# A change to a kernel

A Trainium2 kernel in raw Bass. Each change is traced through the code before it is run; then its result is given, and at the end why.

## The inputs

The reference program's inputs, by name, type and shape:

~~~text
x: float32 [4096, 128]
adj: float32 [4096, 4096]
L0_gnn_h0: float32 [4096, 128]
L0_gnn_a: float32 [256, 1]
L0_gnn_temp: float32 [5]
L1_gnn_weight: float32 [128, 128]
L1_gnn_bias: float32 [128]
L2_gnn_gcn_w: float32 [128, 128]
L2_gnn_gcn_b: float32 [128]
L2_gnn_ln_g: float32 [128]
L2_gnn_ln_b: float32 [128]
L2_gnn_w_in: float32 [128, 512]
L2_gnn_conv_w: float32 [256, 4]
L2_gnn_conv_b: float32 [256]
L2_gnn_w_xp: float32 [256, 40]
L2_gnn_w_dt: float32 [8, 256]
L2_gnn_b_dt: float32 [256]
L2_gnn_A_log: float32 [256, 16]
L2_gnn_D_skip: float32 [256]
L2_gnn_w_out: float32 [256, 128]
L3_gnn_W: float32 [128, 128]
L3_gnn_B: float32 [128]
~~~

## The kernel

This version passes the check below. Parts that the changes do not touch are left out, as marked.

~~~python
from contextlib import ExitStack
import concourse.bass as bass
from concourse import mybir
ALU = mybir.AluOpType
ACT = mybir.ActivationFunctionType
AX_X = mybir.AxisListType.X
F32, BF16, F16 = mybir.dt.float32, mybir.dt.bfloat16, mybir.dt.float16
F8, U8, I32 = mybir.dt.float8e4, mybir.dt.uint8, mybir.dt.int32
RMAX = bass.bass_isa.ReduceOp.max
P = 128
N = 4096
D = 128
NT = N // P
BANK = 512
COLS = D + 3
ALPHA = 0.2
THRESH = 1e-6
EPS = 1e-5
SUMSCALE = 16384.0
HALFMAX = 30000.0
ROWNORM = 11.32
SPREAD = 14.0
DI = 256
NH = DI // P
DS = 16
DTR = 8
KC = 4
T = 1024
NCH = N // T
TB = T // BANK
TPC = T // P
class Chain:
    def __init__(self, eng, sem):
        self.eng, self.sem, self.start, self.per = eng, sem, 0, None
    def begin(self, idx=0, per=None):
        self.idx, self.k = idx, 0
        self.per = self.per if per is None else per
    def mark(self, ins):
        self.k += 1
        ins.then_inc(self.sem, 1)
        return self.k
    def need(self, k):
        at = self.start + k
        if self.per is not None:
            at = at + self.idx * self.per
        self.eng.wait_ge(self.sem, at)
    def __call__(self, ins):
        self.need(self.mark(ins))
        return ins
    def end(self, tiles=1):
        if self.per is None:
            self.per = self.k
        assert self.per * tiles == self.k
    def close(self, n=1):
        self.start += n * self.per
        self.per = None
def build(nc, A, out):
    ctx = ExitStack()
    with ctx:
        ctx.enter_context(nc.allow_non_contiguous_dma(reason="a few small vectors go to one element a partition"))
        sb = lambda n, s, d: ctx.enter_context(nc.sbuf_tensor(n, s, d))
        sem = lambda n: ctx.enter_context(nc.semaphore(n))
# ... lines 63 to 70 left out
        s1r = sb("s1r", [P, 2, N], BF16)
# ... lines 72 to 74 left out
        idf = sb("idf", [P, P], F32)
# ... lines 76 to 101 left out
        EE = sb("EE", [P, 2, NT], F32)
# ... lines 103 to 125 left out
        mv = sb("mv", [P, 2], F32)
        bn8 = sb("bn8", [P, TPC, 6], F32)
        mv8 = sb("mv8", [P, TPC, 2], F32)
        rstd8 = sb("rstd8", [P, TPC], F32)
        nb8 = sb("nb8", [P, TPC], F32)
        rstd = sb("rstd", [P, 2], F32)
        xTt = sb("xTt", [P, 2, P], F32)
        state = sb("state", [P, NH * DS], F32)
        xn = sb("xn", [P, 2, D], F32)
        flag = sb("flag", [P, 1], I32)
# ... lines 136 to 140 left out
        PS = ctx.enter_context(nc.psum_tensor("PS", [P, 8, BANK], F32))
        stS = nc.dram_tensor("scratch_s1T", [NT, P, N], U8).ap()
        stM = nc.dram_tensor("scratch_mT", [NT, P, N], U8).ap()
        f2d = nc.dram_tensor("scratch_f2", [1, N], F32).ap()
        bcd = nc.dram_tensor("scratch_bc", [2 * DS, N], F32).ap()
# ... lines 146 to 148 left out
        h0_rows = A["L0_gnn_h0"].rearrange("(t p) d -> t p d", p=P)
        out_rows = out.rearrange("(t p) d -> t p d", p=P)
        S = {n: sem(n) for n in (
            "pad", "s_f2d", "s_flag", "s_x", "s_w", "s_id", "s_tr0", "s_xT", "s_f", "s_fc", "s_col", "s_red", "s_ex", "s_exd", "s_y0", "s_y0a", "s_init",
            "v_chain", "t_chain", "a_chain", "g_chain", "p_w",
            "adj0", "adj1", "a_s1", "a_adjT", "a_adjE", "a_s1Tp", "a_s1E", "a_s2", "a_prod", "a_ta", "a_tail", "a_feat", "a_low", "a_spl", "a_stS0", "a_stS1", "a_stM0", "a_stM1",
            "b_ldS0", "b_ldS1", "b_ldM0", "b_ldM1", "b_h0", "b_h1", "b_s2", "b_prod", "b_ta", "b_var", "b_std", "b_x1", "b_xTp", "b_xTe", "b_y", "b_hi", "b_tail", "b_low", "b_cp",
            "c_ldM0", "c_ldM1", "c_prod", "c_ta", "c_var", "c_std", "c_x", "c_xTp", "c_xTe", "c_y", "c_hi", "c_low", "c_cp",
            "d_ldM0", "d_ldM1", "d_prod", "d_ta", "d_var", "d_std", "d_x", "d_xTp", "d_xTe",
            "m_x", "m_u", "m_z", "m_sz", "m_dbc", "m_dbcE", "m_dt", "m_sp", "m_dtu", "m_dtE", "m_dts", "m_dtc", "m_bcS", "m_B0", "m_B1", "m_B2", "m_B3", "m_C0", "m_C1", "m_C2", "m_C3", "m_r",
            "m_dA", "m_dBu", "m_h", "m_st", "m_hC", "m_y", "m_yg", "m_yo", "m_o", "m_var", "m_std", "m_x3", "m_out", "m_s0")}
        S.update({"g_" + n: sem("g_" + n) for n in ("bar", "in", "adj", "ask", "did", "rows", "tr", "trE", "prod", "end",
                                                    "hx", "hT", "hE", "px", "pT", "pE", "py", "fin", "std", "out")})
        def passed(eng):
            eng.sem_inc(S["pad"], 1)
        def rows(ap):
            return ap.rearrange("p a n -> p (a n)").bitcast(F32)[:, 0:4 * T].rearrange("p (k t) -> p k t", t=T)
        u4, dt4 = rows(y1b[:, :, :]), rows(y2b[:, :, :])
        dtu4 = feat[:, :, :].rearrange("p t d -> p (t d)").rearrange("p (k t) -> p k t", t=T)
        sz4 = y1[:, :, :].rearrange("p t d -> p (t d)")[:, 0:8 * T].bitcast(F32).rearrange("p (k t) -> p k t", t=T)
        tmp = rows(s1r[:, :, :])
        lnw, ex = tmp[:, 0:2, :], tmp[:, 2:4, :]
        yg = s1T[:, :, :].rearrange("p a n -> p (a n)").bitcast(F32).rearrange("p (k t) -> p k t", t=T)
        dbcs = tmp[0:DTR + 2 * DS, 0, :]
        zt = ex[:, 0, :].rearrange("p (t d) -> p t d", d=D)
        zo = ex[:, 1, :].rearrange("p (t d) -> p t d", d=D)
        BC = adjt[:, :, :].rearrange("p a n -> p (a n)").rearrange("p (s k t) -> p s k t", k=2, t=T)
        NB = 4
# ... lines 177 to 179 left out
        NHC = len(hC)
        PER = NH * DS
        CR = {"m_h": 2, "m_dBu": NB, "m_hC": NB, "m_st": 4, "m_y": NHC, "m_yg": 2 * NH, "m_o": 2, "m_yo": 2, "m_x3": 2,
              "m_bcS": 16, "m_out": 32}
        def sums_at(h):
            return 0
        def decay(i):
            return bank2(TB + TB * (i % 2))
        FRONT = 6
        PE_AHEAD = {8: range(8), 10: range(8, 16), 12: range(16, 18), 14: range(18, 20), 16: range(20, 22), 18: [22], 20: [23], 26: [24], 28: [25]}
        ACT_AHEAD = {11: [0], 13: [1], 15: [2], 17: [3], 19: [4], 21: [5], 23: [6], 24: [7, 8], 25: [9, 10], 26: [11, 12], 28: [13], 30: [14]}
        DVE_AHEAD = {30: [0]}
        SYNC_AHEAD = 23
        PE_D = {10: range(16), 12: range(16, 20), 14: range(20, 22), 16: range(22, 24), 24: range(24, 26)}
        ACT_D = {10: range(2), 12: range(2, 4), 14: [4], 16: [5, 6], 18: [7, 8], 20: [9, 10], 22: [11, 12], 26: [13, 14]}
        DVE_D = {28: [0]}
        SYNC_D = {18: [0]}
        EARLY = 8
        assert min(*PE_AHEAD, *ACT_AHEAD, *DVE_AHEAD) >= EARLY
        def halves(ap, a):
            if isinstance(a, int):
                return ap[:, NH * (a % 2):NH * (a % 2) + NH, :]
            return ap[:, bass.ds((a & 1) * NH, NH), :]
        def half(ap, a, h):
            if isinstance(a, int):
                return ap[:, NH * (a % 2) + h, :]
            return ap[:, bass.ds((a & 1) * NH + h, 1), :].rearrange("p o t -> p (o t)")
        def chunks(eng, ahead, parts, steps, tail, c0):
            for k in range(parts if c0 else 0):
                ahead(k, c0, 0)
            steps(c0, 0, 0, EARLY, True)
            def chunk(c, a, more):
                steps(c, a, EARLY, PER, more)
                tail(c, a, more, lambda *hooks: steps(c + 1, a + 1, 0, EARLY, True, *hooks) if more else None)
            with eng.Fori(0, NCH - 1) as a:
                chunk(a + c0 if c0 else a, a, True)
            chunk(c0 + NCH - 1, NCH - 1, False)
        def between(parts, f):
            def part(ks):
                return lambda: [f(k) for k in ks]
            return {it: part(ks) for it, ks in parts.items()}
        def bank2(b):
            return PS[:, b:b + TB, :].rearrange("p b n -> p (b n)")
        skip = h0t
        def skips(v):
            for h in range(NH):
                v.tensor_scalar(skip[:, h, :], idf[:], dskip[:, h:h + 1], None, ALU.mult).then_inc(S["m_s0"], 1)
        def mamba_sync(q, c0, part=None):
            def ahead(k, c, a):
                q.wait_ge(S["m_dbcE"], c + 1)
                passed(q)
                q.dma_start(bcd[:, bass.ds(a * T, T)], dbcs[DTR:DTR + 2 * DS, :]).then_inc(S["m_bcS"], 16)
            def steps(c, a, lo, hi, more):
                if lo == 0:
                    q.wait_ge(S["m_bcS"], c * 16 + (CR["m_bcS"] + 16))
                for i in range(lo, hi):
                    n = i % DS
                    q.wait_ge(S["m_dBu"], c * PER + (CR["m_dBu"] + i + 1 - NB))
                    passed(q)
                    q.dma_start(BC[:, i % NB, 0, :], bcd[n:n + 1, bass.ds(a * T, T)].rearrange("o t -> (o t)").partition_broadcast(P)).then_inc(S[f"m_B{i % NB}"], 16)
                    q.wait_ge(S["m_hC"], c * PER + (CR["m_hC"] + i + 1 - NB))
                    passed(q)
                    q.dma_start(BC[:, i % NB, 1, :], bcd[DS + n:DS + n + 1, bass.ds(a * T, T)].rearrange("o t -> (o t)").partition_broadcast(P)).then_inc(S[f"m_C{i % NB}"], 16)
                    if more and i == SYNC_AHEAD:
                        ahead(0, c + 1, a + 1)
            def tail(c, a, more, early):
                early()
                if not c0:
                    q.wait_ge(S["m_x3"], c + (CR["m_x3"] + 1))
                    passed(q)
                    q.dma_start(out.rearrange("(t p) d -> p t d", p=P)[:, bass.ds(a * TPC, TPC), :], zo).then_inc(S["m_out"], 16)
            if part is not None:
                return ahead(part, 0, 0)
            chunks(q, ahead, 1, steps, tail, c0)
        def mamba_pe(p, c0, part=None):
            if c0 or part == 0:
                p.wait_ge(S["m_s0"], 8 if c0 else 4)
                p.wait_ge(S["d_xTe"], TPC)
            front = lambda h: FRONT if part is None else FRONT - TB + TB * h
            def ahead(k, c, a):
                u_, b = halves(u4, a), k % TB
                if k < 16:
                    h, b, tap = k // 8, k // KC % TB, k % KC
                    if k == 0:
                        p.wait_ge(S["m_o"], c + (CR["m_o"] - 1))
                        p.wait_ge(S["m_dtc"], c * NH)
                    elif k == 8 and part is None:
                        p.wait_ge(S["m_u"], c * NH + 1)
                    ins = p.matmul(PS[:, front(h) + b, :], wtap[:, tap, h * P:(h + 1) * P], h2T[:, bass.ds(a * T + (b * BANK + tap), BANK)], start=(tap == 0), stop=(tap == KC - 1))
                    if k % 8 == 7:
                        ins.then_inc(S["m_x"], 1)
                elif k < 20:
                    h = k // TB % NH
                    if k == 16:
                        p.wait_ge(S["m_u"], c * NH + NH)
                    elif k == 18 and part is None:
                        p.wait_ge(S["m_sz"], c * NH + 1)
                    ins = p.matmul(PS[:, front(h) + b, :], win[:, DI + h * P:DI + (h + 1) * P], h2T[:, bass.ds(a * T + (b * BANK + KC - 1), BANK)], start=True, stop=True)
                    if b == TB - 1:
                        ins.then_inc(S["m_z"], 1)
                elif k < 22:
                    if b == 0:
                        p.wait_ge(S["m_sz"], c * NH + NH)
                    for h in range(NH):
                        ins = p.matmul(PS[0:DTR + 2 * DS, front(0) + b, :], wxp[:, h, :], half(u4, a, h)[:, b * BANK:(b + 1) * BANK], start=(h == 0), stop=(h == NH - 1))
                    if b == TB - 1:
                        ins.then_inc(S["m_dbc"], 1)
                elif k >= 24:
                    h = k - 24
                    p.wait_ge(S["m_sp"], c * NH + NH)
                    if h == 0 or part is not None:
                        p.wait_ge(S["m_dtE"], c * NH + NH)
                    else:
                        p.wait_ge(S["m_dtc"], c * NH + h)
                    passed(p)
                    terms = (half(dt4, a, h), lnw[:, h, :], half(dtu4, a, h), ex[:, h, :])
                    for b in range(TB):
                        for n, term in enumerate(terms):
                            ins = p.matmul(PS[:, front(h) + b, :], idf[:], term[:, b * BANK:(b + 1) * BANK], start=(n == 0), stop=(n == 3))
                    ins.then_inc(S["m_dts"], 1)
                else:
                    h = k - 22
                    if h == 0:
                        p.wait_ge(S["m_dbcE"], c + 1)
                    elif part is None:
                        p.wait_ge(S["m_dtE"], c * NH + h)
                    for b in range(TB):
                        ins = p.matmul(PS[:, front(h) + b, :], wdt[:, h * P:(h + 1) * P], dbcs[0:DTR, b * BANK:(b + 1) * BANK], start=True, stop=True)
                    ins.then_inc(S["m_dt"], 1)
            def steps(c, a, lo, hi, more):
                for i in range(lo, hi):
                    if more:
                        for k in PE_AHEAD.get(i, ()):
                            ahead(k, c + 1, a + 1)
                    h, n = i // DS, i % DS
                    if n == 0:
                        p.wait_ge(S["m_yg"], c * NH + (CR["m_yg"] + h))
                        passed(p)
                        for b in range(TB):
                            p.matmul(PS[:, sums_at(h) + b, :], skip[:, h, :], half(u4, a, h)[:, b * BANK:(b + 1) * BANK], start=True, stop=False)
                    p.wait_ge(S["m_hC"], c * PER + (CR["m_hC"] + i + 1))
                    for b in range(TB):
                        ins = p.matmul(PS[:, sums_at(h) + b, :], idf[:], hC[i % NHC][:, b * BANK:(b + 1) * BANK], start=False, stop=(n == DS - 1))
                    ins.then_inc(S["m_y"], 1)
            def tail(c, a, more, early):
                p.wait_ge(S["m_dtc"], c * NH + (2 * NH if more else NH))
                p.wait_ge(S["m_yg"], c * NH + (CR["m_yg"] + NH))
                passed(p)
                for t in range(TPC):
                    for h in range(NH):
                        ins = p.matmul(PS[:, FRONT + t // 4, t % 4 * D:t % 4 * D + D], yg[:, h, t * P:(t + 1) * P], wout[:, h, :], start=(h == 0), stop=(h == NH - 1))
                ins.then_inc(S["m_yo"], 1)
                early()
            if part is not None:
                return ahead(part, 0, 0)
            chunks(p, ahead, 26, steps, tail, c0)
        def mamba_scalar(s, ch, c0, part=None):
            front = [bank2(FRONT if part is None else FRONT - TB + TB * h) for h in range(NH)]
            def ahead(k, c, a):
                if k < 2:
                    if k == 0:
                        s.wait_ge(S["m_yg"], c * NH + (CR["m_yg"] - NH))
                    s.wait_ge(S["m_x"], c * NH + k + 1)
                    passed(s)
                    s.activation(half(u4, a, k), front[k], ACT.Silu, bias=convb[:, k:k + 1]).then_inc(S["m_u"], 1)
                elif k < 4:
                    h = k - 2
                    s.wait_ge(S["m_z"], c * NH + h + 1)
                    s.wait_ge(S["m_yo"], c + (CR["m_yo"] - 1))
                    passed(s)
                    s.activation(half(sz4, a, h), front[h], ACT.Silu).then_inc(S["m_sz"], 1)
                elif k == 4:
                    s.wait_ge(S["m_dbc"], c + 1)
                    s.wait_ge(S["m_dts"], c * NH)
                    s.wait_ge(S["m_bcS"], c * 16 + CR["m_bcS"])
                    s.activation(dbcs, front[0][0:DTR + 2 * DS, :], ACT.Copy).then_inc(S["m_dbcE"], 1)
                elif k < 7:
                    h = k - 5
                    if h == 0:
                        ch.begin(a, 4 * NH)
                        s.wait_ge(S["m_x3"], c + (CR["m_x3"] - 1))
                        if not c0:
                            s.wait_ge(S["m_out"], c * 16 + (CR["m_out"] - 16))
                    s.wait_ge(S["m_dt"], c * NH + h + 1)
                    ch(s.activation(ex[:, h, :], front[h], ACT.Abs, bias=bdt[:, h:h + 1]))
                    passed(s)
                    s.activation(half(dt4, a, h), front[h], ACT.Relu, bias=bdt[:, h:h + 1]).then_inc(S["m_dtE"], 1)
                elif k >= 13:
                    h = k - 13
                    s.wait_ge(S["m_dts"], c * NH + h + 1)
                    passed(s)
                    s.activation(half(dt4, a, h), front[h], ACT.Copy).then_inc(S["m_dtc"], 1)
                else:
                    j, h = (k - 7) // NH, (k - 7) % NH
                    w = half(dtu4, a, h)
                    if j == 0:
                        ch(s.activation(ex[:, h, :], ex[:, h, :], ACT.Exp, scale=-1.0))
                    elif j == 1:
                        passed(s)
                        ch(s.activation(w, ex[:, h, :], ACT.Identity, bias=1.0))
                    else:
                        if h == 0:
                            s.wait_ge(S["m_dt"], c * NH + NH)
                            s.wait_ge(S["m_bcS"], c * 16 + (CR["m_bcS"] + 16))
                        passed(s)
                        ch(s.activation(lnw[:, h, :], w, ACT.Ln))
                        passed(s)
                        s.activation(w, w, ACT.Identity, bias=1.0, scale=-1.0).then_inc(S["m_sp"], 1)
                        if h == NH - 1:
                            ch.end()
            def steps(c, a, lo, hi, more, hooks={}):
                for i in range(lo, hi):
                    h, n = i // DS, i % DS
                    if i == 0:
                        s.wait_ge(S["m_dtu"], c + 1)
                    s.wait_ge(S["m_h"], c * PER + (i + 1))
                    passed(s)
                    s.activation(decay(i), half(dt4, a, h), ACT.Exp, scale=Aneg[:, h, n:n + 1]).then_inc(S["m_dA"], 1)
                    if more:
                        for k in ACT_AHEAD.get(i, ()):
                            ahead(k, c + 1, a + 1)
                    if i in hooks:
                        hooks[i]()
            def tail(c, a, more, early):
                def root():
                    s.wait_ge(S["m_var"], c + 1)
                    if c0:
                        s.activation(rstd8[:], mv8[:, :, 1], ACT.Sqrt, bias=sc[:, 12:13]).then_inc(S["m_std"], 1)
                    else:
                        s.activation(rstd8[:], mv8[:, :, 1], ACT.Sqrt, bias=sc[:, 28:29], scale=1.0 + EPS).then_inc(S["m_std"], 1)
                def scaled():
                    s.wait_ge(S["m_r"], c + 1)
                    if not c0:
                        s.wait_ge(S["m_out"], c * 16 + (CR["m_out"] - 16))
                    passed(s)
                    for t in range(TPC):
                        dst = xs[:, bass.ds(a * TPC + t, 1), :].rearrange("p o d -> p (o d)") if c0 else zo[:, t, :]
                        ins = s.activation(dst, zt[:, t, :], ACT.Identity, scale=rstd8[:, t:t + 1], bias=nb8[:, t:t + 1])
                    ins.then_inc(S["m_x3"], 1)
                if more:
                    early({6: root, 7: scaled})
                else:
                    root()
                    scaled()
            if part is not None:
                return ahead(part, 0, 0)
            if not c0:
                s.wait_ge(S["d_xTe"], NT)
            chunks(s, ahead, 15, steps, tail, c0)
            ch.close(NCH)
        def mamba_gpsimd(g, c0):
            def steps(c, a, lo, hi, more):
                g.wait_ge(S["m_dtu"], c + 1)
                for i in range(lo, hi):
                    h, n = i // DS, i % DS
                    g.wait_ge(S[f"m_B{i % NB}"], c * (16 * PER // NB) + 16 * (i // NB + 1))
                    g.wait_ge(S["m_h"], c * PER + (i + 1))
                    g.wait_ge(S["m_hC"], c * PER + (CR["m_hC"] + i - 2))
                    passed(g)
                    g.tensor_tensor(dBu[:, i % 2, :], half(dtu4, a, h), BC[:, i % NB, 0, :], ALU.mult).then_inc(S["m_dBu"], 1)
            chunks(g, None, 0, steps, lambda c, a, more, early: early(), c0)
        def mamba_vector(v, ct, c0, part=None):
            def ahead(k, c, a):
                v.wait_ge(S["m_dtc"], c * NH + NH)
                v.tensor_tensor(halves(dtu4, a), halves(dt4, a), halves(u4, a), ALU.mult).then_inc(S["m_dtu"], 1)
            def gated(c, a, h):
                v.wait_ge(S["m_yo"], c + CR["m_yo"])
                v.wait_ge(S["m_y"], c * PER + (CR["m_y"] + DS * (h + 1)))
                v.tensor_tensor(yg[:, h, :], bank2(sums_at(h)), half(sz4, a, h), ALU.mult).then_inc(S["m_yg"], 1)
            def steps(c, a, lo, hi, more, hooks={}):
                def readout(i):
                    h, n = i // DS, i % DS
                    v.wait_ge(S["m_h"], c * PER + (CR["m_h"] + i + 1))
                    v.tensor_copy(state[:, i:i + 1], hh[:, i % 4, T - 1:T]).then_inc(S["m_st"], 1)
                    v.wait_ge(S[f"m_C{i % NB}"], c * (16 * PER // NB) + 16 * (i // NB + 1))
                    v.wait_ge(S["m_y"], c * PER + (i + 1))
                    v.tensor_tensor(hC[i % NHC], hh[:, i % 4, :], BC[:, i % NB, 1, :], ALU.mult).then_inc(S["m_hC"], 1)
                for i in range(lo, hi):
                    v.wait_ge(S["m_dA"], c * PER + i + 1)
                    v.wait_ge(S["m_dBu"], c * PER + (CR["m_dBu"] + i + 1))
                    v.wait_ge(S["m_st"], c * PER + (i + 1))
                    v.wait_ge(S["m_hC"], c * PER + (CR["m_hC"] + i - 3))
                    v.tensor_tensor_scan(hh[:, i % 4, :], decay(i), dBu[:, i % 2, :], state[:, i:i + 1], ALU.mult, ALU.add).then_inc(S["m_h"], 1)
                    if i > lo:
                        readout(i - 1)
                    if more:
                        for k in DVE_AHEAD.get(i, ()):
                            ahead(k, c + 1, a + 1)
                    if i == DS + 1:
                        gated(c, a, 0)
                    if i in hooks:
                        hooks[i]()
                readout(hi - 1)
            def tail(c, a, more, early):
                def norms():
                    ct.begin(a, 3)
                    r = xs[:, bass.ds(a * TPC, TPC), :]
                    v.wait_ge(S["m_yo"], c + (CR["m_yo"] + 1))
                    ct(v.tensor_tensor(zt, PS[:, FRONT:FRONT + TB, :].rearrange("p b (t d) -> p (b t) d", d=D), r, ALU.add))
                    v.sem_inc(S["m_o"], 1)
                    for t in range(TPC):
                        ins = v.bn_stats(bn8[:, t, :], zt[:, t, :])
                    ct(ins)
                    passed(v)
                    for t in range(TPC):
                        ins = v.bn_aggr(mv8[:, t, :], bn8[:, t, :])
                    ins.then_inc(S["m_var"], 1)
                def roots():
                    v.wait_ge(S["m_std"], c + 1)
                    ct(v.reciprocal(rstd8[:], rstd8[:]))
                    v.scalar_tensor_tensor(out=nb8[:], in0=mv8[:, :, 0], scalar=-1.0, in1=rstd8[:], op0=ALU.mult, op1=ALU.mult).then_inc(S["m_r"], 1)
                    ct.end()
                if more:
                    early({1: lambda: gated(c, a, NH - 1), 4: norms, 6: roots})
                else:
                    gated(c, a, NH - 1)
                    norms()
                    roots()
            if part is not None:
                return ahead(part, 0, 0)
            chunks(v, ahead, 1, steps, tail, c0)
            ct.close(NCH)
        A0, A1 = adjt[:, 0, :], adjt[:, 1, :]
        GT = s1r[:, :, :].rearrange("p a n -> p (a n)").bitcast(F32)
        KEYS1, KEYS2, CONV, GCN, DIST = range(5)
        ASKS = [2, 2, 1, 1, 3]
        RHS = [xs, feat, feat, feat, feat]
        STEPS = [17, 14, 7, 6, 9]
        NEG = -9000000000000000.0
        def if_general(eng, body):
            eng.wait_ge(S["s_flag"], 1)
            r = eng.value_load(flag[0:1, 0:1])
            with eng.If(r > 0):
                eng.drain().then_inc(S["g_bar"], 1)
                eng.wait_ge(S["g_bar"], 5)
                body(eng)
        def general_sync(q):
            q.dma_start(xs[:, :, :], A["x"].rearrange("(t p) d -> p t d", p=P)).then_inc(S["g_in"], 16)
            q.dma_start(f2row[:, 0:N], f2d[0].partition_broadcast(P)).then_inc(S["g_in"], 16)
            q.dma_start(W3[:], A["L3_gnn_W"]).then_inc(S["g_in"], 16)
            q.dma_start(b3row[:], A["L3_gnn_B"].partition_broadcast(P)).then_inc(S["g_in"], 16)
            for m in range(5):
                if m == DIST:
                    mamba_sync(q, NCH)
                    q.wait_ge(S["m_dBu"], CR["m_dBu"] + 2 * NCH * PER)
                    q.wait_ge(S["m_hC"], CR["m_hC"] + 2 * NCH * PER)
                with q.Fori(0, NT) as it:
                    q.wait_ge(S["g_end"], it + (1 + m * NT))
                    passed(q)
# ... lines 529 to 536 left out
        def general_pe(p):
            def product(m):
                with p.Fori(0, NT) as it:
                    p.wait_ge(S["g_rows"], it + (1 + m * NT))
                    for g in range(8):
                        if g >= 2:
                            p.wait_ge(S["g_trE"], it * 8 + (8 * m * NT + g - 1))
                        for k in range(4):
                            j = 4 * g + k
                            src = A0 if m in (CONV, GCN) else A1
                            ins = p.transpose(PS[:, 4 + g % 2, k * P:(k + 1) * P], src[:, j * P:(j + 1) * P], idf[:])
                        ins.then_inc(S["g_tr"], 1)
                    p.wait_ge(S["g_trE"], it * 8 + (8 * m * NT + 8))
# ... lines 550 to 552 left out
                    if m == GCN:
                        p.wait_ge(S["g_hx"], it + 1)
                        p.transpose(PS[:, 6, 0:P], xn[:, 0, :], idf[:]).then_inc(S["g_hT"], 1)
            def project(k, W):
                with p.Fori(0, NT) as t:
                    p.wait_ge(S["g_px"], t + (1 + k * NT))
                    p.transpose(PS[:, 4, 0:P], xn[:, 0, :], idf[:]).then_inc(S["g_pT"], 1)
                    p.wait_ge(S["g_pE"], t + (1 + k * NT))
                    p.matmul(PS[:, 5, 0:D], xTt[:, 0, :], W[:], start=True, stop=True).then_inc(S["g_py"], 1)
            product(KEYS1)
            product(KEYS2)
# ... lines 564 to 571 left out
        def general_scalar(s, ch):
            def product(m):
                with s.Fori(0, NT) as it:
                    asks = [sum(ASKS[:m]) * NT]
                    def asked():
                        asks[0] += 1
                        s.wait_ge(S["g_ask"], it * ASKS[m] + asks[0])
# ... lines 579 to 589 left out
                    for g in range(8):
                        s.wait_ge(S["g_tr"], it * 8 + (8 * m * NT + g + 1))
                        s.activation(GT[:, g * BANK:(g + 1) * BANK], PS[:, 4 + g % 2, :], ACT.Copy).then_inc(S["g_trE"], 1)
                    if m != KEYS1:
                        asked()
# ... lines 595 to 598 left out
            def project(k):
                with s.Fori(0, NT) as t:
                    s.wait_ge(S["g_pT"], t + (1 + k * NT))
                    s.activation(xTt[:, 0, :], PS[:, 4, 0:P], ACT.Copy).then_inc(S["g_pE"], 1)
# ... lines 603 to 613 left out
        def general_gpsimd(g):
            mamba_gpsimd(g, NCH)
# ... lines 616 to 624 left out
                    def ask(ins):
                        asks[0] += 1
                        ins.then_inc(S["g_ask"], 1)
                        v.wait_ge(S["g_did"], it * ASKS[m] + (base + asks[0]))
# ... lines 629 to 757 left out
        def _(q):
# ... lines 759 to 784 left out
            def step(it, par, static):
                if static is None or static < NT - 2:
                    q.wait_ge(S["a_adjE"], 4 * (it + 1))
                    q.wait_ge(S["a_s1"], it + 1)
                    passed(q)
                    q.dma_start(adjt[:, par, :], adj_rows[bass.ds(it + 2, 1)].rearrange("o p n -> (o p) n")).then_inc(S[f"adj{par}"], 16)
                q.wait_ge(S["a_s1E"], 4 * (it + 1))
                passed(q)
                q.dma_start(stS[bass.ds(it, 1)].rearrange("o p n -> (o p) n"), s1T[:, par, :].bitcast(U8)).then_inc(S[f"a_stS{par}"], 16)
                q.dma_start(stM[bass.ds(it, 1)].rearrange("o p n -> (o p) n"), mT[:, par, :].bitcast(U8)).then_inc(S[f"a_stM{par}"], 16)
# ... lines 795 to 823 left out
                def step(it, par, static):
                    if static == 0:
                        q.wait_ge(S[prev + "_prod"], NT)
                    elif static != 1:
                        q.wait_ge(S[st + "_prod"], it - 1)
                    passed(q)
                    q.dma_start(mT[:, par, :].bitcast(U8), stM[bass.ds(it, 1)].rearrange("o p n -> (o p) n")).then_inc(S[f"{st}_ldM{par}"], 16)
                tiles(q, step, at=between(SYNC_D, lambda k: mamba_sync(q, 0, k)) if st == "d" else {})
            mamba_sync(q, 0)
            q.wait_ge(S["m_out"], CR["m_out"] + 16 * NCH)
            q.wait_ge(S["s_f2d"], 16)
            if_general(q, general_sync)
        @block.tensor
        def _(p):
# ... lines 838 to 855 left out
            p.wait_ge(S["p_w"], 1)
            p.matmul(PS[:, 1, 0:2 * D], ones[:], tb[:, 0:2 * D], start=True, stop=True).then_inc(S["s_f"], 1)
            def step(it, par, static):
                new, old = static is None or static < NT, static is None or static >= 1
                op = 1 - par
                if new:
                    p.wait_ge(S[f"adj{par}"], 16 * (it // 2 + 1) if static is not None else 16 * (it - par) // 2 + 16)
                for g in range(4):
                    if new:
# ... lines 865 to 921 left out
            def turn(st, t, par):
                p.wait_ge(S[st + "_x1" if st == "b" else st + "_x"], t + 1)
                if st == "d" and t is not None:
                    p.wait_ge(S["d_xTe"], t)
                bank = 2 if st == "d" else 4
                p.transpose(PS[:, bank, 0:P], xn[:, par, :], idf[:]).then_inc(S[st + "_xTp"], 1)
            def project(st, W, t, par):
                if W is not None:
                    p.wait_ge(S[st + "_xTe"], t + 1)
                    p.wait_ge(S[st + "_low"], t)
                    p.matmul(PS[:, 5, 0:D], xTt[:, par, :], W[:], start=True, stop=True).then_inc(S[st + "_y"], 1)
            tiles(p, step, lag=2)
            for st, W, y, prev in (("c", Wg, y1, "b"), ("d", None, y2, "c")):
# ... lines 935 to 955 left out
        def _(g):
            g.memset(idf[:], 0.0).then_inc(S["s_id"], 1)
            g.memset(idb[:], 0.0).then_inc(S["s_id"], 1)
            g.wait_ge(S["s_id"], 2)
# ... lines 960 to 965 left out
            def step(it, par, static):
                if static is None or static >= 2:
                    g.wait_ge(S["b_x1"], it - 1)
                    passed(g)
                    g.tensor_tensor(xs[:, bass.ds(it - 2, 1), :].rearrange("p o d -> p (o d)"), xn[:, par, :], b1row[:], ALU.add).then_inc(S["b_cp"], 1)
            tiles(g, step, lag=2)
            def step(it, par, static):
                g.wait_ge(S["c_x"], it + 1)
                g.tensor_copy(xs[:, bass.ds(it, 1), :].rearrange("p o d -> p (o d)"), xn[:, par, :]).then_inc(S["c_cp"], 1)
# ... lines 975 to 978 left out
        def _(s):
            ch = Chain(s, S["a_chain"])
            for g in range(8):
                s.wait_ge(S["s_tr0"], g + 1)
                s.activation(xT[:, g * BANK:(g + 1) * BANK], PS[:, g % 2, :], ACT.Copy).then_inc(S["s_xT"], 1)
            for b in range(8):
                s.wait_ge(S["s_f"], b + 1)
                s.activation(f2row[:, b * BANK:(b + 1) * BANK], PS[:, b, :], ACT.Copy).then_inc(S["s_fc"], 1)
            s.wait_ge(S["s_w"], 16 * 16)
            ch.begin()
# ... lines 989 to 999 left out
            def high():
                s.wait_ge(S["s_y0a"], 1)
                for t in range(NT):
                    s.activation(y1[:, t, 0:D], xs[:, t, :], ACT.Copy, scale=Es[:, 0, t:t + 1])
                    s.activation(y2[:, t, 0:D], xs[:, t, :], ACT.Copy, scale=Es[:, 1, t:t + 1]).then_inc(S["s_init"], 1)
            def step(it, par, static):
# ... lines 1006 to 1013 left out
                if static is None or static < NT:
                    for g in range(4):
# ... lines 1016 to 1019 left out
                        passed(s)
                        s.activation(mT[:, par, g * 1024:(g + 1) * 1024], PS[:, 4 + g % 2, :].bitcast(BF16), ACT.Copy, saturate=False).then_inc(S["a_adjE"], 1)
                if static is None or static < NT:
                    for g in range(4):
# ... lines 1024 to 1027 left out
                        passed(s)
                        s.activation(s1T[:, par, g * 1024:(g + 1) * 1024], PS[:, 6 + g % 2, :].bitcast(BF16), ACT.Copy, saturate=False).then_inc(S["a_s1E"], 1)
                if par == 1 and (static is None or static >= 3):
                    s.wait_ge(S["a_feat"], it - 1)
# ... lines 1032 to 1038 left out
            def rstd_step(st, t, par):
                s.wait_ge(S[st + "_var"], t + 1)
                s.activation(rstd[:, par:par + 1], mv[:, 1:2], ACT.Sqrt, bias=sc[:, 12:13]).then_inc(S[st + "_std"], 1)
            def evac_xT(st, t, par):
                s.wait_ge(S[st + "_xTp"], t + 1)
                s.activation(xTt[:, par, :], PS[:, 4, 0:P], ACT.Copy).then_inc(S[st + "_xTe"], 1)
# ... lines 1045 to 1074 left out
            def step(it, par, static):
                if static is None or static >= 2:
                    t = it - 2
                    s.wait_ge(S["d_xTp"], t + 1)
                    s.activation(h2T[:, bass.ds(t * P + 3, P)], PS[:, 2, 0:P], ACT.Identity, scale=lng[:, 0:1], bias=lnb[:, 0:1]).then_inc(S["d_xTe"], 1)
                if static is None or static < NT:
                    s.wait_ge(S["d_prod"], it + 1)
                    if static is None or static >= 2:
                        s.wait_ge(S["d_x"], it - 1)
                    s.activation(ta[:, par, 0:D], PS[:, par, D:2 * D], ACT.Copy, scale=sc[:, 13:14]).then_inc(S["d_ta"], 1)
                    rstd_step("d", it, par)
# ... lines 1086 to 1089 left out
        def _(v):
# ... lines 1091 to 1145 left out
            def firstlow():
                for t in range(NT):
                    v.wait_ge(S["s_init"], t + 1)
                    v.scalar_tensor_tensor(out=y1[:, t, COLS:COLS + D], in0=xs[:, t, :], scalar=Es[:, 0, t:t + 1], in1=y1[:, t, 0:D], op0=ALU.mult, op1=ALU.subtract)
                    ins = v.scalar_tensor_tensor(out=y2[:, t, COLS:COLS + D], in0=xs[:, t, :], scalar=Es[:, 1, t:t + 1], in1=y2[:, t, 0:D], op0=ALU.mult, op1=ALU.subtract)
                    ins.then_inc(S["s_y0"], 1)
            ct = Chain(v, S["g_chain"])
            tt = Chain(v, S["t_chain"])
            def row(ap, t):
                return ap[:, bass.ds(t, 1), :].rearrange("p o d -> p (o d)")
            def step(it, par, static):
# ... lines 1157 to 1178 left out
            def rest(t, par, static):
                v.wait_ge(S["a_s1E"], 4 * t + 4)
                if static is None or static >= 3:
                    v.wait_ge(S["a_prod"], t - 1)
                v.tensor_tensor(s2w[:, par, :], mw[:, par, :], s1w[:, par, :], ALU.bitwise_xor).then_inc(S["a_s2"], 1)
# ... lines 1184 to 1201 left out
            def pair(t):
# ... lines 1203 to 1219 left out
                ct(v.tensor_scalar(hi, lo, -THRESH, THRESH, ALU.max, ALU.min))
                v.tensor_tensor(feat[:, bass.ds(t, 2), :], lo, hi, ALU.subtract).then_inc(S["a_feat"], 2)
                ct.end(2)
            def low(t):
                v.wait_ge(S["a_spl"], t + 1)
                for k, y in ((0, y1b), (1, y2b)):
                    ins = v.scalar_tensor_tensor(out=y[:, bass.ds(t, 1), D:2 * D].rearrange("p o d -> p (o d)"), in0=row(feat, t), scalar=Es2[:, k, bass.ds(t, 1)],
                                                 in1=y[:, bass.ds(t, 1), 0:D].rearrange("p o d -> p (o d)"), op0=ALU.mult, op1=ALU.subtract)
                ins.then_inc(S["a_low"], 1)
# ... lines 1229 to 1251 left out
            def norm(st, z, dst, par, inc):
                ct(v.bn_stats(bn6[:], z))
                passed(v)
                v.bn_aggr(mv[:], bn6[:]).then_inc(S[st + "_var"], 1)
                v.wait_ge(S[st + "_std"], inc)
                ct(v.reciprocal(rstd[:, par:par + 1], rstd[:, par:par + 1]))
                return v.tensor_scalar(dst, z, mv[:, 0:1], rstd[:, par:par + 1], ALU.subtract, ALU.mult)
            def stepB(it, par, static):
                if static is None or static < NT:
                    masks(it, par, static)
                if static is None or 1 <= static <= NT:
                    tailB(it - 1, 1 - par, static is None or static >= 3)
                if static is None or static >= 3:
                    lowpart("b", y1, feat, dsc, it - 3)
# ... lines 1266 to 1283 left out
            def masks(it, par, static):
                v.wait_ge(S[f"b_ldS{par}"], (it - par) * 8 + 16)
                v.wait_ge(S[f"b_ldM{par}"], (it - par) * 8 + 16)
                if static is None or static >= 2:
                    v.wait_ge(S["b_prod"], it - 1)
                passed(v)
                v.tensor_tensor(s2w[:, par, :], mw[:, par, :], s1w[:, par, :], ALU.bitwise_xor).then_inc(S["b_s2"], 1)
            def lowpart(st, y, keep, scale, t):
                v.wait_ge(S[st + "_hi"], t + 1)
                sca = scale[:, bass.ds(t, 1)] if keep is not None else scale
                hi = y[:, bass.ds(t, 1), 0:D].rearrange("p o d -> p (o d)")
                low = y[:, bass.ds(t, 1), D:2 * D].rearrange("p o d -> p (o d)")
                if keep is not None:
                    v.tensor_scalar(row(keep, t), PS[:, 5, 0:D], sca, None, ALU.mult)
                v.scalar_tensor_tensor(out=low, in0=PS[:, 5, 0:D], scalar=sca, in1=hi, op0=ALU.mult, op1=ALU.subtract).then_inc(S[st + "_low"], 1)
            tiles(v, stepB, lag=3)
            ct.close(NT)
# ... lines 1301 to 1319 left out
            def stepD(it, par, static):
                ct.begin(it)
                v.wait_ge(S["d_ta"], it + 1)
                ct(v.scalar_tensor_tensor(out=tb[:, 0:D], in0=PS[:, par, 0:D], scalar=sc[:, 13:14], in1=ta[:, par, 0:D], op0=ALU.mult, op1=ALU.add))
                ct(v.tensor_tensor(tb[:, 0:D], tb[:, 0:D], bgrow[:], ALU.add))
                ct(v.tensor_scalar(tb[:, 0:D], tb[:, 0:D], 0.0, None, ALU.max))
                if static is None or static >= 2:
                    v.wait_ge(S["d_xTp"], it - 1)
                norm("d", tb[:, 0:D], xn[:, par, :], par, it + 1).then_inc(S["d_x"], 1)
                v.wait_ge(S["d_x"], it + 1)
                ct.end()
# ... lines 1331 to 1341 left out
_INS = ['x', 'adj', 'L0_gnn_h0', 'L0_gnn_a', 'L0_gnn_temp', 'L1_gnn_weight', 'L1_gnn_bias', 'L2_gnn_gcn_w', 'L2_gnn_gcn_b', 'L2_gnn_ln_g', 'L2_gnn_ln_b', 'L2_gnn_w_in', 'L2_gnn_conv_w', 'L2_gnn_conv_b', 'L2_gnn_w_xp', 'L2_gnn_w_dt', 'L2_gnn_b_dt', 'L2_gnn_A_log', 'L2_gnn_D_skip', 'L2_gnn_w_out', 'L3_gnn_W', 'L3_gnn_B']
_OUTS = [((4096, 128), 'float32')]
def kernel(**inputs):
# ... lines 1345 to 1350 left out
    for name in _INS:
        a = _np.ascontiguousarray(inputs[name])
        arrays[f"in_{name}_dram"] = a
        args[name] = nc.dram_tensor(f"in_{name}_dram", a.shape, _mybir.dt.from_np(a.dtype), kind="ExternalInput").ap()
    shape, dtype = _OUTS[0]
    out = nc.dram_tensor("out_0_dram", shape, _mybir.dt.from_np(_np.dtype(dtype)), kind="ExternalOutput").ap()
# ... lines 1357 to 1360 left out
~~~

## The check

Each version is built for the chip and then run in the instruction-level simulator with its race detector on. The run must end, and the outputs must be finite and agree with the reference within bounds. A version can fail by a data race, a semaphore race, a deadlock, NaN or inf, wrong values, a read of memory that it has not written, or a refusal by the build. The simulator fills memory that was never written with NaN and refuses most reads of bytes that still belong to an earlier tile.

## Change 1, to the kernel above

~~~diff
--- before.py
+++ after.py
@@ -155,7 +155,7 @@
             "b_ldS0", "b_ldS1", "b_ldM0", "b_ldM1", "b_h0", "b_h1", "b_s2", "b_prod", "b_ta", "b_var", "b_std", "b_x1", "b_xTp", "b_xTe", "b_y", "b_hi", "b_tail", "b_low", "b_cp",
             "c_ldM0", "c_ldM1", "c_prod", "c_ta", "c_var", "c_std", "c_x", "c_xTp", "c_xTe", "c_y", "c_hi", "c_low", "c_cp",
             "d_ldM0", "d_ldM1", "d_prod", "d_ta", "d_var", "d_std", "d_x", "d_xTp", "d_xTe",
-            "m_x", "m_u", "m_z", "m_sz", "m_dbc", "m_dbcE", "m_dt", "m_sp", "m_dtu", "m_dtE", "m_dts", "m_dtc", "m_bcS", "m_B0", "m_B1", "m_B2", "m_B3", "m_C0", "m_C1", "m_C2", "m_C3", "m_r",
+            "m_x", "m_u", "m_z", "m_sz", "m_dbc", "m_dbcE", "m_dt", "m_sp", "m_dtu", "m_dtE", "m_dts", "m_dtc", "m_lp", "m_bcS", "m_B0", "m_B1", "m_B2", "m_B3", "m_C0", "m_C1", "m_C2", "m_C3", "m_r",
             "m_dA", "m_dBu", "m_h", "m_st", "m_hC", "m_y", "m_yg", "m_yo", "m_o", "m_var", "m_std", "m_x3", "m_out", "m_s0")}
         S.update({"g_" + n: sem("g_" + n) for n in ("bar", "in", "adj", "ask", "did", "rows", "tr", "trE", "prod", "end",
                                                     "hx", "hT", "hE", "px", "pT", "pE", "py", "fin", "std", "out")})
@@ -187,12 +187,12 @@
             return bank2(TB + TB * (i % 2))
         FRONT = 6
         PE_AHEAD = {8: range(8), 10: range(8, 16), 12: range(16, 18), 14: range(18, 20), 16: range(20, 22), 18: [22], 20: [23], 26: [24], 28: [25]}
-        ACT_AHEAD = {11: [0], 13: [1], 15: [2], 17: [3], 19: [4], 21: [5], 23: [6], 24: [7, 8], 25: [9, 10], 26: [11, 12], 28: [13], 30: [14]}
-        DVE_AHEAD = {30: [0]}
+        ACT_AHEAD = {11: [0], 13: [1], 15: [2], 17: [3], 19: [4], 21: [5], 23: [6], 24: [7, 8], 25: [9, 10], 26: [11, 12], 29: [13], 31: [14]}
+        DVE_AHEAD = {28: [0]}
         SYNC_AHEAD = 23
-        PE_D = {10: range(16), 12: range(16, 20), 14: range(20, 22), 16: range(22, 24), 24: range(24, 26)}
-        ACT_D = {10: range(2), 12: range(2, 4), 14: [4], 16: [5, 6], 18: [7, 8], 20: [9, 10], 22: [11, 12], 26: [13, 14]}
-        DVE_D = {28: [0]}
+        PE_D = {10: range(16), 12: range(16, 20), 14: range(20, 22), 16: range(22, 24)}
+        ACT_D = {10: range(2), 12: range(2, 4), 14: [4], 16: [5, 6], 18: [7, 8], 20: [9, 10], 22: [11, 12]}
+        DVE_D = {24: [0], 26: [1], 28: [2, 3]}
         SYNC_D = {18: [0]}
         EARLY = 8
         assert min(*PE_AHEAD, *ACT_AHEAD, *DVE_AHEAD) >= EARLY
@@ -229,28 +229,28 @@
                 q.wait_ge(S["m_dbcE"], c + 1)
                 passed(q)
                 q.dma_start(bcd[:, bass.ds(a * T, T)], dbcs[DTR:DTR + 2 * DS, :]).then_inc(S["m_bcS"], 16)
-            def steps(c, a, lo, hi, more):
-                if lo == 0:
-                    q.wait_ge(S["m_bcS"], c * 16 + (CR["m_bcS"] + 16))
-                for i in range(lo, hi):
-                    n = i % DS
-                    q.wait_ge(S["m_dBu"], c * PER + (CR["m_dBu"] + i + 1 - NB))
+            if part is not None:
+                return ahead(part, 0, 0)
+            def chunk(c, a, more):
+                q.wait_ge(S["m_bcS"], c * 16 + (CR["m_bcS"] + 16))
+                def row(k, i):
+                    done = ("m_dBu", "m_hC")[k]
+                    q.wait_ge(S[done], c * PER + (CR[done] + i + 1 - NB))
                     passed(q)
-                    q.dma_start(BC[:, i % NB, 0, :], bcd[n:n + 1, bass.ds(a * T, T)].rearrange("o t -> (o t)").partition_broadcast(P)).then_inc(S[f"m_B{i % NB}"], 16)
-                    q.wait_ge(S["m_hC"], c * PER + (CR["m_hC"] + i + 1 - NB))
-                    passed(q)
-                    q.dma_start(BC[:, i % NB, 1, :], bcd[DS + n:DS + n + 1, bass.ds(a * T, T)].rearrange("o t -> (o t)").partition_broadcast(P)).then_inc(S[f"m_C{i % NB}"], 16)
+                    n = DS * k + i % DS
+                    q.dma_start(BC[:, i % NB, k, :], bcd[n:n + 1, bass.ds(a * T, T)].rearrange("o t -> (o t)").partition_broadcast(P)).then_inc(S[f"m_{'BC'[k]}{i % NB}"], 16)
+                row(0, 0)
+                for i in range(PER):
+                    if i + 1 < PER:
+                        row(0, i + 1)
+                    row(1, i)
                     if more and i == SYNC_AHEAD:
                         ahead(0, c + 1, a + 1)
-            def tail(c, a, more, early):
-                early()
-                if not c0:
-                    q.wait_ge(S["m_x3"], c + (CR["m_x3"] + 1))
-                    passed(q)
-                    q.dma_start(out.rearrange("(t p) d -> p t d", p=P)[:, bass.ds(a * TPC, TPC), :], zo).then_inc(S["m_out"], 16)
-            if part is not None:
-                return ahead(part, 0, 0)
-            chunks(q, ahead, 1, steps, tail, c0)
+            if c0:
+                ahead(0, c0, 0)
+            with q.Fori(0, NCH - 1) as a:
+                chunk(a + c0 if c0 else a, a, True)
+            chunk(c0 + NCH - 1, NCH - 1, False)
         def mamba_pe(p, c0, part=None):
             if c0 or part == 0:
                 p.wait_ge(S["m_s0"], 8 if c0 else 4)
@@ -262,7 +262,7 @@
                     h, b, tap = k // 8, k // KC % TB, k % KC
                     if k == 0:
                         p.wait_ge(S["m_o"], c + (CR["m_o"] - 1))
-                        p.wait_ge(S["m_dtc"], c * NH)
+                        p.wait_ge(S["m_dtu"], c * NH)
                     elif k == 8 and part is None:
                         p.wait_ge(S["m_u"], c * NH + 1)
                     ins = p.matmul(PS[:, front(h) + b, :], wtap[:, tap, h * P:(h + 1) * P], h2T[:, bass.ds(a * T + (b * BANK + tap), BANK)], start=(tap == 0), stop=(tap == KC - 1))
@@ -286,16 +286,16 @@
                         ins.then_inc(S["m_dbc"], 1)
                 elif k >= 24:
                     h = k - 24
-                    p.wait_ge(S["m_sp"], c * NH + NH)
-                    if h == 0 or part is not None:
+                    if h == 0:
+                        p.wait_ge(S["m_sp"], c * NH + NH)
                         p.wait_ge(S["m_dtE"], c * NH + NH)
                     else:
-                        p.wait_ge(S["m_dtc"], c * NH + h)
+                        p.wait_ge(S["m_dtu"], c * NH + h)
                     passed(p)
                     terms = (half(dt4, a, h), lnw[:, h, :], half(dtu4, a, h), ex[:, h, :])
                     for b in range(TB):
                         for n, term in enumerate(terms):
-                            ins = p.matmul(PS[:, front(h) + b, :], idf[:], term[:, b * BANK:(b + 1) * BANK], start=(n == 0), stop=(n == 3))
+                            ins = p.matmul(PS[:, FRONT + b, :], idf[:], term[:, b * BANK:(b + 1) * BANK], start=(n == 0), stop=(n == 3))
                     ins.then_inc(S["m_dts"], 1)
                 else:
                     h = k - 22
@@ -322,7 +322,7 @@
                         ins = p.matmul(PS[:, sums_at(h) + b, :], idf[:], hC[i % NHC][:, b * BANK:(b + 1) * BANK], start=False, stop=(n == DS - 1))
                     ins.then_inc(S["m_y"], 1)
             def tail(c, a, more, early):
-                p.wait_ge(S["m_dtc"], c * NH + (2 * NH if more else NH))
+                p.wait_ge(S["m_dtu"], c * NH + (2 * NH if more else NH))
                 p.wait_ge(S["m_yg"], c * NH + (CR["m_yg"] + NH))
                 passed(p)
                 for t in range(TPC):
@@ -390,8 +390,8 @@
             def steps(c, a, lo, hi, more, hooks={}):
                 for i in range(lo, hi):
                     h, n = i // DS, i % DS
-                    if i == 0:
-                        s.wait_ge(S["m_dtu"], c + 1)
+                    if n == 0:
+                        s.wait_ge(S["m_dtc"], c * NH + h + 1)
                     s.wait_ge(S["m_h"], c * PER + (i + 1))
                     passed(s)
                     s.activation(decay(i), half(dt4, a, h), ACT.Exp, scale=Aneg[:, h, n:n + 1]).then_inc(S["m_dA"], 1)
@@ -416,6 +416,10 @@
                         dst = xs[:, bass.ds(a * TPC + t, 1), :].rearrange("p o d -> p (o d)") if c0 else zo[:, t, :]
                         ins = s.activation(dst, zt[:, t, :], ACT.Identity, scale=rstd8[:, t:t + 1], bias=nb8[:, t:t + 1])
                     ins.then_inc(S["m_x3"], 1)
+                    if not c0:
+                        s.wait_ge(S["m_x3"], c + (CR["m_x3"] + 1))
+                        passed(s)
+                        s.dma_start(out.rearrange("(t p) d -> p t d", p=P)[:, bass.ds(a * TPC, TPC), :], zo).then_inc(S["m_out"], 16)
                 if more:
                     early({6: root, 7: scaled})
                 else:
@@ -429,19 +433,35 @@
             ch.close(NCH)
         def mamba_gpsimd(g, c0):
             def steps(c, a, lo, hi, more):
-                g.wait_ge(S["m_dtu"], c + 1)
                 for i in range(lo, hi):
                     h, n = i // DS, i % DS
+                    if n == 0:
+                        g.wait_ge(S["m_dtu"], c * NH + h + 1)
                     g.wait_ge(S[f"m_B{i % NB}"], c * (16 * PER // NB) + 16 * (i // NB + 1))
                     g.wait_ge(S["m_h"], c * PER + (i + 1))
-                    g.wait_ge(S["m_hC"], c * PER + (CR["m_hC"] + i - 2))
+                    g.wait_ge(S["m_st"], c * PER + (CR["m_st"] + i - 2))
                     passed(g)
                     g.tensor_tensor(dBu[:, i % 2, :], half(dtu4, a, h), BC[:, i % NB, 0, :], ALU.mult).then_inc(S["m_dBu"], 1)
             chunks(g, None, 0, steps, lambda c, a, more, early: early(), c0)
         def mamba_vector(v, ct, c0, part=None):
             def ahead(k, c, a):
-                v.wait_ge(S["m_dtc"], c * NH + NH)
-                v.tensor_tensor(halves(dtu4, a), halves(dt4, a), halves(u4, a), ALU.mult).then_inc(S["m_dtu"], 1)
+                if part is None:
+                    v.wait_ge(S["m_dtc"], c * NH + k + 1)
+                    v.tensor_tensor(half(dtu4, a, k), bank2(FRONT), half(u4, a, k), ALU.mult).then_inc(S["m_dtu"], 1)
+                elif k == 0:
+                    v.wait_ge(S["m_sp"], NH)
+                    v.tensor_tensor(ex, halves(dtu4, a), ex, ALU.add).then_inc(S["m_lp"], 1)
+                elif k == 1:
+                    v.wait_ge(S["m_lp"], 1)
+                    v.tensor_tensor(ex, lnw, ex, ALU.add).then_inc(S["m_lp"], 1)
+                elif k == 2:
+                    v.wait_ge(S["m_lp"], 2)
+                    v.sem_inc(S["m_dts"], NH)
+                    v.wait_ge(S["m_dtE"], NH)
+                    v.tensor_tensor(halves(dt4, a), halves(dt4, a), ex, ALU.add).then_inc(S["m_dtc"], NH)
+                else:
+                    v.wait_ge(S["m_dtc"], NH)
+                    v.tensor_tensor(halves(dtu4, a), halves(dt4, a), halves(u4, a), ALU.mult).then_inc(S["m_dtu"], NH)
             def gated(c, a, h):
                 v.wait_ge(S["m_yo"], c + CR["m_yo"])
                 v.wait_ge(S["m_y"], c * PER + (CR["m_y"] + DS * (h + 1)))
@@ -490,14 +510,14 @@
                     v.scalar_tensor_tensor(out=nb8[:], in0=mv8[:, :, 0], scalar=-1.0, in1=rstd8[:], op0=ALU.mult, op1=ALU.mult).then_inc(S["m_r"], 1)
                     ct.end()
                 if more:
-                    early({1: lambda: gated(c, a, NH - 1), 4: norms, 6: roots})
+                    early({0: lambda: ahead(1, c + 1, a + 1), 1: lambda: gated(c, a, NH - 1), 4: norms, 6: roots})
                 else:
                     gated(c, a, NH - 1)
                     norms()
                     roots()
             if part is not None:
                 return ahead(part, 0, 0)
-            chunks(v, ahead, 1, steps, tail, c0)
+            chunks(v, ahead, NH, steps, tail, c0)
             ct.close(NCH)
         A0, A1 = adjt[:, 0, :], adjt[:, 1, :]
         GT = s1r[:, :, :].rearrange("p a n -> p (a n)").bitcast(F32)
~~~

### Trace

1. The diff, hunk by hunk.
- Semaphore list: adds `m_lp`.
- Schedules: `ACT_AHEAD` moves parts 13 and 14 to steps 29 and 31. `DVE_AHEAD` moves to 28. `PE_D` loses 24 and 25, `ACT_D` loses 13 and 14, and `DVE_D` runs 0 to 3 at tiles 24, 26, 28, 28.
- `mamba_sync`: own loop, B row i+1 sent before C row i. The output DMA leaves.
- `mamba_pe`: waits on `m_dtc` become `m_dtu`, and the dts products always go to banks 6 and 7.
- `mamba_scalar`: waits `m_dtc` at n == 0, and issues the output DMA.
- `mamba_gpsimd`: waits `m_dtu` per half, and `m_st` replaces `m_hC`.
- `mamba_vector`: per-half `dtu4` product from PSUM, four startup parts, and a hook at step 0.

2. Startup arithmetic. ScalarE leaves relu in `dt4`, exp(-|x|) in `ex`, ln(1+ex) in `lnw`, and 1-(1+ex) in `w` (`dtu4`). The old PE sum adds these four. VectorE now computes ex = w+ex, ex = lnw+ex, dt4 = dt4+ex: the same four terms. Shapes are [P, 2, T] F32 in SBUF from partition 0, which is legal. `m_sp` >= 2 covers `w`, `lnw` and `ex`, since `ch` waits for each Ln before the last Identity. `m_lp` >= 1 and 2 cover the same-engine reads after writes, which the Trainium skill, "VectorE: DVE Perf Modes", says need a semaphore. `m_dtE` >= 2 covers relu. The final product waits `m_dtc` >= 2.

3. Does the early `v.sem_inc(S["m_dts"], NH)` release `ex` too soon? It follows `m_lp` >= 2, so the `lnw` read is complete, and `lnw` row 0 is what ScalarE part 4 overwrites. `ex` is still to be read. ScalarE part 5 of chunk 1 writes it at step 21, after the wait `m_dtc` >= 2 at step 16. That increment comes from the `dt4` addition which reads `ex`. Closed.

4. Mixed incrementers. `m_dts` gets 2 from VectorE, then PE increments for chunk 1. PE part 0 of chunk 1 first waits `m_dtu` >= 2, later in VectorE order. `m_dtc` gets 2 from VectorE. ScalarE adds its own only at step 29, after waiting for 2 at step 16. No wait has two possible sources. An increment of 2 also appears in `a_feat`.

5. PSUM at the start. Part mode uses banks 4 and 5 for h = 0, and 6 and 7 for h = 1. The last part readers are Abs and Relu. PE chunk 1 parts 0 to 7 write banks 6 and 7 after `m_dtu` >= 2, which follows `m_dtE` >= 2. ScalarE itself overwrites banks 4 and 5 with decay. The left-out D loop is not guessed at; its printed `turn` waits `d_x` before transposing.

6. Steady cycle, chunk 0 preparing chunk 1.
- ScalarE step 26 finishes `m_sp` = 4. PE part 24 at its step 26 waits that and `m_dtE` = 4, writes banks 6 and 7, and sets `m_dts` = 3.
- ScalarE step 29 copies to `dt4` and sets `m_dtc` = 3. Its decay(29) needs `m_h` >= 30, so with the credit of 2 it needs scans 0 to 27.
- VectorE at step 28 has issued scan 28 and readout 27, then waits `m_dtc` >= 3. No cycle.
- VectorE reads banks 6 and 7 only after the ScalarE copy, so the two do not collide. It sets `m_dtu` = 3.
- PE part 25 at step 28 waits `m_dtu` >= 3 and overwrites the banks after both readers. `m_dts` = 4.
- ScalarE step 31 needs scans 0 to 29, which VectorE can now reach, and sets `m_dtc` = 4.
- VectorE hook 0 of chunk 1 waits for 4, then sets `m_dtu` = 4. PE's tail waits 0 + 2*NH = 4.

7. Can hook 0 block itself? Scan 0 of chunk 1 needs decay(0), gated by `m_dtc` >= 3, and dBu(0), gated by `m_dtu` >= 3. Both are earlier. Hook 1 `gated` needs PE's 32 sums, which precede PE's tail. The last tail waits `m_dtu` >= 3*2+2 = 8, which is reached.

8. `dtu4` scratch. PE part 24 reads half 0 before VectorE replaces half 0. Part 25 reads half 1, and VectorE replaces it only after `m_dtc` for h = 1. Gpsimd takes half 0 at step 0 and half 1 at step 16, each with its own count. Chunks alternate by parity.

9. Gpsimd slots. dBu(i) waits `m_h` >= i+1, meaning scans up to i-2 are done, exactly the previous user of slot i % 2. B(i) is waited on. The removed `m_hC` guarded nothing that gpsimd touches, and `m_st` asks for copy i-3, older than that scan's successor. Fine.

10. Sync order. B(i+1) needs dBu(i-3). C(i) needs hC(i-4). At i = 0 credits of 4 satisfy both. At i = 23, `ahead` waits `m_dbcE` for the next chunk, made at ScalarE step 19; B24 and C23 are already out. At i = 31 no B follows. Every row is sent once, and the per-slot totals stay 8 per chunk.

11. Output DMA on ScalarE. `m_x3` >= c+3 is the completion of this chunk's `scaled`, so `zo` is written. ACT may issue an HWDGE copy. The final `m_out` wait is 32+64 = 96, met by four copies.

12. Is `zo` reused safely? Part 5 for c = 2 waits 48, copy 0 complete. For c = 3 it waits 64, copy 1 complete. Then `scaled` for c = 3 also waits only 3*16+16 = 64, whereas copy 2 would give 80. Between issuing copy 2 at step 7 of chunk 3 and that rewrite lie steps 8 to 31, the projection and the normalisation. The threshold itself is unchanged, but the copy used to share the sync queue with later B and C rows and now does not. The Trainium skill, "DMA: Bandwidth & Descriptors", says completion on a queue is not FIFO, so the old placement gave no guaranteed order either. The 512 KiB copy is a few microseconds against 24 scans of 1024 elements, about 1 µs each at least. This stays as a residual risk, not as a certain overlap.

13. General path. VectorE's two startup parts wait `m_dtc` 9 and 10, and PE part 25 waits `m_dtu` >= 9 between them. ScalarE part 14 follows. No cycle, and the totals continue from 8.

14. Weighing. Counts, banks and arithmetic close on every printed line. The riskiest new PSUM access is VectorE's read of `bank2(FRONT)`, closed by `m_dtc` before it and `m_dtu` after it. The open point is the last rewrite of `zo`, a possible data race only if copy 2 is held up or the detector credited the old queue order. A pass is the forecast, with B as the alternative.

Verdict before the run: it passes the check (chance of passing: 62 in 100).

### Result

The version failed with a data race.

~~~text
RaceCondition: Single-core race (core 0)
WRITE(s1r) without proper synchronization with prior op READ(s1r) that updates m_out to 80, but this WRITE only waited on m_out >= 64. The prior op is SDMA packets on HWDGE queue of Activation (qActDynamicHW) engines 0,1,2,3,4,5,6,7,8,9,10,11,12,13,14,15 (#2 on engine 0).
Prior Instruction I-7819 : ACT DMACopy out=[dt.float32@out_0_dram_set:R[Activation_tmp_7817][[128, 128], [16384, 8], [1, 128]], R64[Activation_bcreg1_lo:Activation_bcreg1_hi]] in=[dt.float32@s1r_set+3072:[[4096, 128], [128, 8], [1, 128]], R64[Activation_bcreg1_lo:Activation_bcreg1_hi]] queue=qActDynamicHW mode=Copy oob_is_err=True cce_op=AluOpType.bypass single_packet=False ant_dge_precooked=True  update:S[m_out]+=16
Current Instruction I-7900 : ACT Activation out=[dt.float32@s1r_set+3072:[[4096, 128], [1, 128]]] in=[dt.float32@s1r_set+2048:[[4096, 128], [1, 128]], dt.float32@nb8_set:[[8, 128], [1, 1]], dt.float32@rstd8_set:[[8, 128], [1, 1]], 0] func=ActivationFunctionType.Identity 
~~~

## Trying a fix

Step 12 found it. I-7819 is copy 2's read of `zo` inside `s1r`, raising `m_out` to 80; I-7900 is the last `scaled` Identity writing `zo`, covered only by 64. The repair must wait for 80 there; part 5's threshold already matches the copies issued before it.

~~~diff
--- before.py
+++ after.py
@@ -411,5 +411,5 @@
                     s.wait_ge(S["m_r"], c + 1)
                     if not c0:
-                        s.wait_ge(S["m_out"], c * 16 + (CR["m_out"] - 16))
+                        s.wait_ge(S["m_out"], c * 16 + CR["m_out"])
                     passed(s)
                     for t in range(TPC):
~~~

The wait in `scaled` becomes 32, 48, 64 and 80 for chunks 0 to 3. The credit of 32 and the copies already issued supply each value, so no wait needs its own copy and the final 96 stands. For chunks 1 and 2, part 5 already waited for the same count. The copy stays on ScalarE. A fault in the remaining tail or the general path could still show, but the reported write came near the end of the run. Chance of passing: 91 in 100.

The patched version passed the check.

The run confirms that a wait for 80 before the last `scaled` removes the reported race and that no further fault shows in the checked run; the patched version was not run on a chip. The patch cures the fault: the last rewrite of `zo` now follows copy 2's completion. It gives up only the overlap of copy 2 with that rewrite, and the copy stays on ScalarE's queue. Waits for chunks 0 to 2 add no order, since part 5 had already asked for those counts. I-7900 writes at offset 3072, the start of `zo`, so it is the first of the eight Identities of the last `scaled`, not the last of them.

## Why change 1 failed

The deciding rule, from the message and the Trainium skill's page "DMA: Bandwidth & Descriptors", is that a compute instruction may rewrite a buffer only once the read by the DMA is known to be over, here by waiting for its full count.

Before the change, B and C rows followed copy 2 on the sync queue. VectorE waited for the full counts of the C rows, GpSimd for those of the B rows, and `m_r` passed that order to ScalarE. That this is what the checker credited is likely.

On a chip the overlap is permitted, but about 24 scans lie between; harm is unclear and not run.

The trace in hindsight. Step 12 found the pair of accesses and the short count, then called it "a residual risk, not as a certain overlap", weighing copy time against scan time. The checker asks for an ordering, not a likely gap, and in the failing version no printed wait supplies one. The patched version differs from it in that one threshold.

The step's claim that "the old placement gave no guaranteed order either" is also false. Completion is not FIFO when a later DMA uses fewer engines than the earlier one. Here the copy and the broadcast rows both have 128 as their slowest dimension on each side, so each uses all 16 engines. Within one ring, a later packet's write comes after an earlier packet's read, so the full count of a later row proved that copy 2 had finished reading `zo`.

Moving the copy to another queue removed that protection, so step 14's forecast of a pass did not follow from step 12. Step 14's "Counts, banks and arithmetic close on every printed line" is false as well: the wait for 64 in the last `scaled` does not cover copy 2, which raises `m_out` to 80.

To carry over. When a DMA moves to another engine's queue, list the later DMAs on the old queue whose waited full counts had covered it, and recount the buffer's own semaphore for the last chunk, where look-ahead waits are absent. A gap in time closes no such question.
